# Residual input kept on chip in a ring of five input buffers, replacing the second load from DRAM

A Trainium2 kernel in raw Bass, reviewed for correctness before it was run.

## The reference

~~~python
import numpy as np
import jax
import jax.numpy as jnp
def _softmax(x, axis=-1):
    return jax.nn.softmax(x, axis=axis)
def _gelu(x):
    return jax.nn.gelu(x, approximate=True)
def _silu(x):
    return jax.nn.silu(x)
def _sigmoid(x):
    return jax.nn.sigmoid(x)
def _layernorm(x, axis=-1, eps=1e-05):
    m = jnp.mean(x, axis=axis, keepdims=True)
    v = jnp.var(x, axis=axis, keepdims=True)
    return (x - m) / jnp.sqrt(v + eps)
def _scatter_add(tgt, idx, src, axis=0):
    return tgt.at[idx].add(src)
def _segment_sum(src, seg, n):
    return jax.ops.segment_sum(src, seg, n)
kernel_name = 'mk_seq_postln_d1_jaxref_r8_4a6538'
def setup_inputs(seed: int=0):
    np.random.seed(seed)
    _w = jnp.asarray
    def _L0_attn_setup():
        import jax, jax.numpy as jnp
        import numpy as np
        D_MODEL = 128
        NUM_HEADS = 16
        HEAD_DIM = D_MODEL // NUM_HEADS
        MAX_SEQ_LEN = 256
        def _rope_tables(seq_len, head_dim):
            inv_freq = 1.0 / 10000.0 ** (jnp.arange(0, head_dim, 2, dtype=jnp.float32) / head_dim)
            pos = jnp.arange(seq_len, dtype=jnp.float32)
            freqs = jnp.einsum('i,j->ij', pos, inv_freq)
            return (jnp.cos(freqs), jnp.sin(freqs))
        def _apply_rope(x, cos_half, sin_half):
            x_even = x[..., ::2]
            x_odd = x[..., 1::2]
            rot_even = x_even * cos_half - x_odd * sin_half
            rot_odd = x_even * sin_half + x_odd * cos_half
            return jnp.stack([rot_even, rot_odd], axis=-1).reshape(x.shape)
        key = jax.random.key(seed)
        ks = jax.random.split(key, 9)
        B, S = (2, 256)
        glorot = lambda k: jax.random.normal(k, (D_MODEL, D_MODEL), dtype=jnp.float32) * (1.0 / np.sqrt(D_MODEL))
        return {'x': jax.random.normal(ks[0], (B, S, D_MODEL), dtype=jnp.float32), 'wq': glorot(ks[1]), 'bq': jnp.zeros((D_MODEL,), jnp.float32), 'wk': glorot(ks[2]), 'bk': jnp.zeros((D_MODEL,), jnp.float32), 'wv': glorot(ks[3]), 'bv': jnp.zeros((D_MODEL,), jnp.float32), 'wo': glorot(ks[4]), 'bo': jnp.zeros((D_MODEL,), jnp.float32)}
    _L0_attn_in = _L0_attn_setup()
    def _L0_ffn_setup():
        import jax, jax.numpy as jnp
        import numpy as np
        H = 128
        E = 8
        B, S = (4, 256)
        key = jax.random.key(seed)
        k1, k2, k3, k4 = jax.random.split(key, 4)
        x = jax.random.normal(k1, (B, S, H), dtype=jnp.float32)
        wg = jax.random.normal(k2, (H, E), dtype=jnp.float32) * 0.02
        W = jax.random.normal(k3, (E, H, H), dtype=jnp.float32) * 0.02
        b = jax.random.normal(k4, (E, H), dtype=jnp.float32) * 0.02
        return {'x': x, 'wg': wg, 'W': W, 'b': b}
    _L0_ffn_in = _L0_ffn_setup()
    _d = {'L0_attn_x': _L0_attn_in['x'], 'L0_attn_wq': _L0_attn_in['wq'], 'L0_attn_bq': _L0_attn_in['bq'], 'L0_attn_wk': _L0_attn_in['wk'], 'L0_attn_bk': _L0_attn_in['bk'], 'L0_attn_wv': _L0_attn_in['wv'], 'L0_attn_bv': _L0_attn_in['bv'], 'L0_attn_wo': _L0_attn_in['wo'], 'L0_attn_bo': _L0_attn_in['bo'], 'L0_ffn_wg': _L0_ffn_in['wg'], 'L0_ffn_W': _L0_ffn_in['W'], 'L0_ffn_b': _L0_ffn_in['b']}
    _x0 = _d['L0_attn_x']
    _d['L0_attn_x'] = jax.random.normal(jax.random.fold_in(jax.random.key(seed), 1), (16, 256, 128), dtype=_x0.dtype)
    del _x0
    return _d
def reference(L0_attn_x, L0_attn_wq, L0_attn_bq, L0_attn_wk, L0_attn_bk, L0_attn_wv, L0_attn_bv, L0_attn_wo, L0_attn_bo, L0_ffn_wg, L0_ffn_W, L0_ffn_b):
    def _L0_attn_ref(x, wq, bq, wk, bk, wv, bv, wo, bo):
        import jax, jax.numpy as jnp
        import numpy as np
        D_MODEL = 128
        NUM_HEADS = 16
        HEAD_DIM = D_MODEL // NUM_HEADS
        MAX_SEQ_LEN = 256
        def _rope_tables(seq_len, head_dim):
            inv_freq = 1.0 / 10000.0 ** (jnp.arange(0, head_dim, 2, dtype=jnp.float32) / head_dim)
            pos = jnp.arange(seq_len, dtype=jnp.float32)
            freqs = jnp.einsum('i,j->ij', pos, inv_freq)
            return (jnp.cos(freqs), jnp.sin(freqs))
        def _apply_rope(x, cos_half, sin_half):
            x_even = x[..., ::2]
            x_odd = x[..., 1::2]
            rot_even = x_even * cos_half - x_odd * sin_half
            rot_odd = x_even * sin_half + x_odd * cos_half
            return jnp.stack([rot_even, rot_odd], axis=-1).reshape(x.shape)
        B, S, _ = x.shape
        q = (x @ wq + bq).reshape(B, S, NUM_HEADS, HEAD_DIM)
        k = (x @ wk + bk).reshape(B, S, NUM_HEADS, HEAD_DIM)
        v = (x @ wv + bv).reshape(B, S, NUM_HEADS, HEAD_DIM)
        cos, sin = _rope_tables(S, HEAD_DIM)
        cos = cos[None, :, None, :]
        sin = sin[None, :, None, :]
        q = _apply_rope(q, cos, sin)
        k = _apply_rope(k, cos, sin)
        q = q.transpose(0, 2, 1, 3)
        k = k.transpose(0, 2, 1, 3)
        v = v.transpose(0, 2, 1, 3)
        scores = jnp.einsum('bhqd,bhkd->bhqk', q, k) / jnp.sqrt(jnp.float32(HEAD_DIM))
        causal = jnp.where(jnp.tril(jnp.ones((S, S), jnp.float32)) == 0, -1000000000.0, 0.0)
        scores = scores + causal
        attn = jax.nn.softmax(scores, axis=-1)
        out = jnp.einsum('bhqk,bhkd->bhqd', attn, v)
        out = out.transpose(0, 2, 1, 3).reshape(B, S, D_MODEL)
        return out @ wo + bo
    def _L0_ffn_ref(x, wg, W, b):
        import jax, jax.numpy as jnp
        import numpy as np
        H = 128
        E = 8
        B, S = (4, 256)
        Bb, Ss, Hh = x.shape
        Ee = wg.shape[1]
        T = Bb * Ss
        C = T // Ee
        xt = x.reshape(T, Hh)
        logits = xt @ wg
        probs = jax.nn.softmax(logits, axis=-1)
        idx = jnp.argmax(probs, axis=-1)
        mask = jax.nn.one_hot(idx, Ee, dtype=xt.dtype)
        locations = jnp.cumsum(mask, axis=0) - mask
        mask = mask * (locations < C).astype(xt.dtype)
        gate = jnp.sum(probs * mask, axis=-1)
        loc_s = jnp.sum(locations * mask, axis=-1).astype(jnp.int32)
        loc_oh = jax.nn.one_hot(loc_s, C, dtype=xt.dtype)
        dispatch = mask[:, :, None] * loc_oh[:, None, :]
        combine = gate[:, None, None] * dispatch
        exp_in = jnp.einsum('tec,th->ech', dispatch, xt)
        exp_out = jnp.einsum('ech,efh->ecf', exp_in, W) + b[:, None, :]
        out = jnp.einsum('tec,ecf->tf', combine, exp_out)
        return out.reshape(Bb, Ss, Hh)
    x = L0_attn_x
    x = _layernorm(x + _L0_attn_ref(x, L0_attn_wq, L0_attn_bq, L0_attn_wk, L0_attn_bk, L0_attn_wv, L0_attn_bv, L0_attn_wo, L0_attn_bo), axis=-1)
    x = _layernorm(x + _L0_ffn_ref(x, L0_ffn_wg, L0_ffn_W, L0_ffn_b), axis=-1)
    return x
_drawn_inputs = setup_inputs
def setup_inputs(seed=0):
    import zlib
    import numpy as np
    out = dict(_drawn_inputs(seed))
    spreads = {'L0_attn_bq': (0.0, 0.456),
     'L0_attn_bk': (0.0, 0.573),
     'L0_attn_bv': (0.0, 0.1),
     'L0_attn_bo': (0.0, 0.1)}
    factors = {'L0_ffn_b': 8.0}
    for name, (base, spread) in spreads.items():
        noise = np.random.default_rng([zlib.crc32(name.encode()), seed]).standard_normal(out[name].shape)
        drawn = base * np.exp(spread * noise) if base else spread * noise
        out[name] = jnp.asarray(drawn.astype(out[name].dtype))
    for name, factor in factors.items():
        out[name] = (out[name] * factor).astype(out[name].dtype)
    return out
~~~

## The kernel before

This version passed the check below.

Parts that the change does not touch are left out, as marked.

~~~python
import numpy as np
import concourse.bass as bass
from concourse import mybir
from contextlib import ExitStack
B, S, D = 16, 256, 128
H, HD = 16, 8
E = 8
TOK_TILES = S // 128
CAPACITY = B * S // E
PAIRS, PH = 8, 2
BLK = 64
NBLK = S // BLK
TERMS = 6
Q_PARTS, K_PARTS = ((0, 1, 2), (3, 4), (5,)), ((0, 3, 5), (1, 4), (2,))
SCORE_ROWS = PH * HD * TERMS
MAX_ROWS = 3 * (H // 2)
ONE_ROW = SCORE_ROWS + MAX_ROWS
EPS = 1e-5
NEG = -3.0e9
BIG = float(2.0 ** 100)
SCALE = float(1.0 / np.sqrt(np.float32(HD)))
SHIFT = 20.0
PARTS = 3
V_ROWS = PH * PARTS + PH
G_OUT = V_ROWS * HD
V_ROW = PAIRS * HD
CHUNKS = [((0,), (2 * h, 2 * h + 1)) for h in range(4)]
CHUNKS += [((2,), (0, 1, 2, 3)), ((2,), (4, 5, 6, 7)), ((3,), tuple(range(PAIRS)))]
CHUNKS += [((1,), (2 * h, 2 * h + 1)) for h in range(4)]
NCH = len(CHUNKS)
B_CHUNKS = [(0, (2 * h, 2 * h + 1)) for h in range(4)] + [(1, (g,)) for g in range(PAIRS)]
NB = len(B_CHUNKS)
N_FIRST = 4
LOWS = "DPADPDADPDAP"
SLOTS = 64
PE_AT = dict(
# ... lines 37 to 41 left out
ACT_AT = dict(
# ... lines 43 to 45 left out
DVE_AT = dict(
    low=(160, 163, 165, 167, 172, 174, 177, 193, 195, 205, 206, 221),
    a=(89, 91, 94, 97, 100, 105, 109, 111, 128, 134, 140), sel=(280, 290), inv=(212, 218), add=339, z1=230,
    x1=(234, 235), stats2=341, x1l=240, xl=5, vrest=104, lg=(258, 260, 263, 264, 265, 266), rope=16,
    g=(271, 274, 278, 279, 284))
POOL_AT = dict(
    low=(129, 135, 136, 139, 141, 143, 145, 146, 148, 149, 150, 192), norm=(195, 196), rs1=202, parts=80, vparts=76,
    seen=211, rot=2, rest=(5, 6, 9), out=334)
LAST_AT = [dict(e=(286, 287, 301, 307), sel=(287, 331), add=337), dict()]
CONSTS = {}
def _layout():
    at = 0
    for name, w in (("ident", 128), ("before", 128), ("cos", S), ("sin", S), ("mask_a", BLK), ("mask_b", BLK),
                    ("stacked", BLK), ("head_is", PH), ("tie", E), ("max_sel", H // 2)):
        CONSTS[name] = (at, w)
        at += w
    return at
NCONST = _layout()
# ... lines 64 to 73 left out
def b_width(k):
    return 192 if B_CHUNKS[k][0] == 0 else 448
def b_columns(k):
    return b_width(k) * len(B_CHUNKS[k][1])
def b_parts(k):
    t, groups = B_CHUNKS[k]
    blocks = ((1, 64, 64), (0, 0, 128)) if t == 0 else ((3, 192, 64), (2, 128, 128), (1, 128, 128), (0, 128, 128))
    return [(j, g, b_width(k) * i + sum(w for _, _, w in blocks[:n]), q, w)
            for i, g in enumerate(groups) for n, (j, q, w) in enumerate(blocks)]
def pv_tiles(k):
    t, groups = B_CHUNKS[k]
    blocks = (1, 0) if t == 0 else (3, 2, 1, 0)
    return [(g, j, n == 0, 256 * i + 128 * n) for i, g in enumerate(groups) for n, j in enumerate(blocks)]
def lows_of(who, k=NB):
    return LOWS[:k].count(who)
LOW_SEM = dict(D="low_dve", P="low_pool", A="low_act")
def layer_kernel(nc, x, wq, bq, wk, bk, wv, bv, wo, bo, wg, W, b, const, expert_rows, out):
    f32, fr, bf, hf = mybir.dt.float32, mybir.dt.float32r, mybir.dt.bfloat16, mybir.dt.float16
    ALU, ACT, AX = mybir.AluOpType, mybir.ActivationFunctionType, mybir.AxisListType
    x_t = x.rearrange("b (n p) d -> b p n d", p=128)
    out_t = out.rearrange("b (n p) d -> b p n d", p=128)
    shape = [B, 2, PH, HD, TERMS, PAIRS, S]
    plain = nc.dram_tensor("plain_parts", shape, bf, kind="Internal").ap()
    with ExitStack() as ctx:
        def sb(name, shape, dt=f32):
            return ctx.enter_context(nc.sbuf_tensor(name, shape, dt))
        def pb(name, shape):
            return ctx.enter_context(nc.psum_tensor(name, shape, f32))
        def sem(name):
            return ctx.enter_context(nc.semaphore(name))
# ... lines 104 to 119 left out
        high, low = sb("high", [128, NB, 512], hf), sb("low", [128, NB, 512], hf)
        we_hi, we_lo = sb("we_hi", [128, E, 128], fr), sb("we_lo", [128, E, 128], fr)
        wg_in = sb("wg_in", [128, E])
        wg_parts = sb("wg_parts", [128, 2, E], fr)
        rot_cs = sb("rot_cs", [128, 2, 2, S])
        rot_c, rot_s = rot_cs[:, 0], rot_cs[:, 1]
        rows_in = sb("rows_in", [E, E * 128])
        b_row = sb("b_row", [1, E * 128])
        route_rows = sb("route_rows", [128, E * 128], fr)
        ident_bf = sb("ident_bf", [128, 128], bf)
        mask_a_bf, mask_b_bf = sb("mask_a_bf", [128, BLK], bf), sb("mask_b_bf", [128, BLK], bf)
        stacked_bf = sb("stacked_bf", [128, BLK], bf)
        before_bf, ones_bf = sb("before_bf", [128, 128], bf), sb("ones_bf", [128, 128], bf)
        zero = sb("zero", [128, 1])
        one, minus_half = sb("one", [1, 128]), sb("minus_half", [128, 2])
        x_in = sb("x_in", [128, 2, 128])
        xt_hi = [sb(f"xt_hi{p}", [128, S], fr) for p in range(2)]
        xt_lo = [sb(f"xt_lo{p}", [128, S], fr) for p in range(2)]
        rot = sb("rot", [128, 2, S])
        rot_1, rot_2, rot_3 = (sb(f"rot_{i}", [128, 2, S], bf) for i in (1, 2, 3))
        rot_rest = sb("rot_rest", [128, 2, S])
        v_parts = sb("v_parts", [128, 2, PH, PARTS, V_ROW], bf)
        v_rest = sb("v_rest", [128, 2, 128])
        q_diag = [sb(f"q_diag{p}", [128, PAIRS, NBLK, PH, BLK], bf) for p in range(2)]
        k_plain = [sb(f"k_plain{p}", [128, PAIRS, S], bf) for p in range(2)]
        row_max = sb("row_max", [128, NBLK, PAIRS])
        max_wide, max_rest = sb("max_wide", [128, NBLK, H]), sb("max_rest", [128, NBLK, H])
        max_parts = sb("max_parts", [128, NBLK, 64], bf)
        max_rows = sb("max_rows", [2 * MAX_ROWS, S], bf)
        v_mov = [sb(f"v_mov{p}", [128, NBLK, V_ROWS, V_ROW], bf) for p in range(2)]
        k_diag = [sb(f"k_diag{p}", [128, PAIRS, NBLK, PH, BLK], bf) for p in range(2)]
        q_plain = [sb(f"q_plain{p}", [128, PAIRS, S], bf) for p in range(2)]
        pv_rows = sb("pv_rows", [128, 2, PAIRS, G_OUT])
        inv_den = sb("inv_den", [128, 2, H])
        two_parts, all_parts = sb("two_parts", [128, H, HD]), sb("all_parts", [128, H, HD])
        attn_rows = sb("attn_rows", [128, 2, 128])
        attn = sb("attn", [128, S])
        x_res, y_last = sb("x_res", [128, 2, 128]), sb("y_last", [128, 2, 128])
        z1, z2 = sb("z1", [128, 2, 128]), sb("z2", [128, 2, 128])
        x1 = [sb(f"xn{p}", [128, 2, 128]) for p in range(2)]
        minus_mean = sb("minus_mean", [128, 2])
        y_sel, y_out = sb("y_sel", [128, 2, 128]), sb("y_out", [128, 2, 128])
        st1, mv1, rs1 = sb("st1", [128, 2, 6]), sb("mv1", [128, 2, 2]), sb("rs1", [128, 2])
        st2, mv2, rs2 = sb("st2", [128, 2, 6]), sb("mv2", [128, 2, 2]), sb("rs2", [128, 2])
        x1t_hi, x1t_lo = sb("x1t_hi", [128, S], fr), sb("x1t_lo", [128, S], fr)
        logits = sb("logits", [128, 2, E])
        top, below, e_gate = sb("top", [128, 2]), sb("below", [128, 2, E]), sb("e_gate", [128, 2, E])
        e_sum, gate = sb("e_sum", [128, 2]), sb("gate", [128, 2])
        rank, first = sb("rank", [128, 2, E]), sb("first", [128, 2])
        chosen, chosen_f = sb("chosen", [128, 2, E], bf), sb("chosen_f", [128, 2, E])
        seen = sb("seen", [128, E], bf)
        gate_last = sb("gate_last", [128, 2])
        kept, n_kept, gate_kept = sb("kept", [128, 2, E]), sb("n_kept", [128, 2]), sb("gate_kept", [128, 2])
        route = sb("route", [128, S], fr)
        ps_ab = pb("ps_ab", [128, 4, 512])
        ps_a, ps_b = [ps_ab[:, i, :] for i in range(2)], [ps_ab[:, i, :] for i in range(2, 4)]
        ps_pv = pb("ps_pv", [128, PAIRS, G_OUT])
        ps_m = pb("ps_m", [128, 2, 512])
        ps_n = pb("ps_n", [128, 512])
        y_and_x = ps_n[:, 0:2 * 128].rearrange("p (t f) -> p t f", t=2)
        ps_log = ps_n[:, 0:4 * E].rearrange("p (t w e) -> p t w e", t=2, w=2)
        ps_loc = ps_n[:, 32:32 + 2 * E].rearrange("p (t e) -> p t e", t=2)
        ps_route = ps_n[0:E, 64:64 + S]
        names = []
        names += """w_loaded vw_loaded ident_loaded late_loaded tables_loaded x_loaded res_loaded parts_written
                    aops_loaded0 aops_loaded1 bops_loaded0 bops_loaded1 maxrows_loaded v_loaded
                    one_loaded stored""".split()
        names += """start_dve start_pool start_act swapped w_split consts_done bias_ps bias_done late_dve late_pe out_parted""".split()
        names += """xt_ready xh_done xl_done qk_ready roped rot_done""".split()
        names += """rot1_done rest_done rot2_done rot3_done""".split()
        names += """a_ready a_taken widened parted ex_ready maxrows_done v_ready v1_done vrest_done v2_done v3_done""".split()
        names += """b_ready exp_done subtracted low_dve low_pool low_act pv_ready""".split()
        names += """pv_copied den_done two_done all_done normed turned attn_done y_ready st1_done mv1_done ve1_done
                    rs1_done x1_done""".split()
        names += """x1t_ready x1h_done x1l_done logits_ready logits_done top_done below_done egate_done gate_sum
                    gate_done rank_done first_done chosen_done seen_done loc_ready route_done kept_done nkept_done gk_done
                    moe_ready moe_taken""".split()
        names += """z2_done st2_done mv2_done ve2_done rs2_done nm_done out_done last_done last_stored""".split()
        s_ = {name: sem(name) for name in names}
        def after(eng, name, t, per=1, k=0):
# ... lines 200 to 207 left out
        def parts_free(eng, a):
            after(eng, "parts_written", a, PARTS_WRITTEN)
        def of_seq(v, t):
            return v[t] if isinstance(t, int) else v[bass.ds(t, 1)].squeeze(0)
        def diag_block(t, g, j):
            return t[:, g, j, :, :].rearrange("p h r -> p (h r)")
        def diag_rows(t, hl):
            n = HD * TERMS
            return t[n * hl:n * hl + n, :, :, hl, :].rearrange("p g j r -> p (g j) r")
        def head_rows(parts, hl):
            return parts[hl].rearrange("d t g (j r) -> (d t) (g j) r", r=BLK)
        def max_part(i):
            return max_parts[:, :, 0:2 * MAX_ROWS].rearrange("p j (half t m) -> p j half t m", half=2, t=3)[:, :, :, i, :]
        def by_half(t):
            return t[:, :, :].rearrange("p j (half m) -> p j half m", half=2)
        def expert_bank(d, t):
            return ps_ab[:, 2 * t:2 * t + 2, :] if is_step(d, B - 1) else ps_m
        def x1_of(d, p):
            return x_res if is_step(d, B - 1) else x1[p]
        def gate_of(d):
            return gate_last if is_step(d, B - 1) else gate_kept
        def fine(buf, k):
            n = len(B_CHUNKS[k][1])
            return buf[:, k, :].rearrange("p (g x) -> p g x", g=n)[:, :, BLK:]
        def b_scores(k):
            return ps_b[k % 2][:, 0:b_columns(k)].rearrange("p (g x) -> p g x", x=b_width(k))
        def kept_probs(k):
            return probs[:, lows_of("P", k) % 2, 0:b_columns(k)].rearrange("p (g x) -> p g x", x=b_width(k))
        def low_ready(eng, c, k):
            after(eng, LOW_SEM[LOWS[k]], c, lows_of(LOWS[k]), lows_of(LOWS[k], k + 1))
        def bank_free(eng, c, k):
            if LOWS[k] == "P":
                after(eng, "exp_done", c, NB, k + 1)
            else:
                low_ready(eng, c, k)
        def is_step(s, which):
            return isinstance(s, int) and s == which
        def has(t):
            return not isinstance(t, int) or 0 <= t < B
        def maxima_bank(t, k):
            return (ps_a + ps_b)[k % 4] if is_step(t, 0) else ps_a[k % 2]
        def due(table, name, s, slot, p, half):
            at = table[name]
            for k, pos in enumerate(at if isinstance(at, tuple) else (at,)):
                for lag in range(6):
                    t = s + 2 - lag
                    where = LAST_AT[t - (B - 2)].get(name) if isinstance(t, int) and B - 2 <= t < B else None
                    place = pos if where is None else where[k] if isinstance(where, tuple) else where
                    if place == SLOTS * lag + slot and has(t):
                        yield k, t, (p + lag) % 2, half(2 - lag)
        block = ctx.enter_context(nc.Block())
        def all_steps(eng, step):
            for s in range(-2, B + 2):
                step(s, s % 2, lambda o: (s + o) // 2)
        W_LOADED, VW_LOADED, LATE_LOADED = 4 * 16, 3 * 16, 5 * 16
        PARTS_WRITTEN, OPS_LOADED = 2 * TERMS * 16, (1 + PH) * 16
        @block.sync
        def _(sp):
            sp.dma_start(cst[:, 0:128], const[:, 0:128]).then_inc(s_["ident_loaded"], 16)
            sp.dma_start(x_in[:, :, :], of_seq(x_t, 0)).then_inc(s_["x_loaded"], 16)
            for i, wa, ba in ((0, wq, bq), (2, wk, bk)):
                sp.dma_start(w_in[:, i, :], wa).then_inc(s_["w_loaded"], 16)
                sp.dma_start(bias_rows[:, i, :], ba.rearrange("(o n) -> o n", o=1)).then_inc(s_["w_loaded"], 16)
            sp.dma_start(w_in[:, 4, :], wv).then_inc(s_["vw_loaded"], 16)
            for i, a in ((4, bv), (5, bo)):
                sp.dma_start(bias_rows[:, i, :], a.rearrange("(o n) -> o n", o=1)).then_inc(s_["vw_loaded"], 16)
            sp.dma_start(cst[:, 128:NCONST], const[:, 128:NCONST]).then_inc(s_["tables_loaded"], 16)
            w = s_["late_loaded"]
            sp.dma_start(w_exp[:, :, :], W.rearrange("e f h -> f e h")).then_inc(w, 16)
            sp.dma_start(wo_in[:, :], wo).then_inc(w, 16)
            sp.dma_start(wg_in[:, :], wg).then_inc(w, 16)
            sp.dma_start(b_row[:, :], b.rearrange("(o e) f -> o (e f)", o=1)).then_inc(w, 16)
            sp.dma_start(rows_in[:, :], expert_rows[0:E, :]).then_inc(w, 16)
            def load_b(b, p):
                kp, qp = of_seq(plain, b)[1], of_seq(plain, b)[0]
                sp.dma_start(q_plain[p][0:SCORE_ROWS, :, :], qp.rearrange("h d t g x -> (h d t) g x"))\
                    .then_inc(s_[f"bops_loaded{p}"], 16)
                for hl in range(PH):
                    sp.dma_start(diag_rows(k_diag[p], hl), head_rows(kp, hl)).then_inc(s_[f"bops_loaded{p}"], 16)
            def step(s, p, half):
                n, a, b, c, d, e = s + 2, s + 1, s, s - 1, s - 2, s - 3
                q = 1 - p
                if has(n) and not is_step(s, -2):
                    after(sp, "xt_ready", n)
                    sp.dma_start(x_in[:, :, :], of_seq(x_t, n)).then_inc(s_["x_loaded"], 16)
                if has(d):
                    after(sp, "y_ready", d)
                    sp.dma_start(x_res[:, :, :], of_seq(x_t, d)).then_inc(s_["res_loaded"], 16)
                if has(a):
                    def write(src, part, done):
                        after(sp, done, a, 1, 1)
                        for qk, taus in ((0, Q_PARTS[part]), (1, K_PARTS[part])):
                            for tau in taus:
                                sp.dma_start(of_seq(plain, a)[qk, :, :, tau].rearrange("h d g x -> (h d) (g x)"),
                                             src[:, qk, :]).then_inc(s_["parts_written"], 16)
                    if not (is_step(s, -1) or is_step(s, 0)):
                        write(rot_1, 0, "rot1_done")
                    write(rot_2, 1, "rot2_done")
                    write(rot_3, 2, "rot3_done")
                    after(sp, "parts_written", a, PARTS_WRITTEN, PARTS_WRITTEN)
                    qp, kp = of_seq(plain, a)[0], of_seq(plain, a)[1]
                    if is_step(s, -1) or is_step(s, 0):
                        sp.wait_ge(s_["start_pool"], 1 + 2 * a)
# ... lines 311 to 315 left out
                    if is_step(s, -1) or is_step(s, 0):
                        if is_step(s, -1):
                            sp.wait_ge(s_["start_act"], 1)
                        else:
                            sp.wait_ge(s_["start_pool"], 4)
                        sp.dma_start(words(q_plain[q][ONE_ROW:ONE_ROW + 1, :, :].rearrange("p g x -> p (g x)")),
                                     expert_rows[E:E + 1, :]).then_inc(s_["one_loaded"], 16)
                        load_b(a, q)
                if has(b) and not (is_step(s, 0) or is_step(s, 1)):
                    after(sp, "pv_ready", b - 2, NB, NB)
                    load_b(b, p)
                if has(b):
                    if is_step(s, 0):
                        sp.wait_ge(s_["start_pool"], 5)
# ... lines 330 to 338 left out
            for t in range(2):
                sp.wait_ge(s_["last_done"], t + 1)
                sp.dma_start(of_seq(out_t, B - 1)[:, t, :], y_last[:, t, :]).then_inc(s_["last_stored"], 16)
        @block.gpsimd
        def _(pool):
# ... lines 344 to 348 left out
            def output(e):
# ... lines 350 to 359 left out
                after(pool, "out_done", e, 1, 1)
                pool.dma_start(of_seq(out_t, e), y_out[:, :, :]).then_inc(s_["stored"], 16)
            def normalise(d, t):
                parts = pv_rows[:, t, :, 0:PH * PARTS * HD].rearrange("p g (h i x) -> p g h i x", h=PH, i=PARTS)
# ... lines 364 to 397 left out
            def step(s, p, half):
                for slot in range(SLOTS):
# ... lines 400 to 445 left out
                    for k, n, _, _ in due(POOL_AT, "rest", *now):
# ... lines 447 to 453 left out
                        elif k == 1:
                            after(pool, "rest_done", n, 1, 1)
                            pool.tensor_copy(rot_2[:, :, :], rot_rest[:, :, :]).then_inc(s_["rot2_done"], 1)
                        else:
                            after(pool, "rot2_done", n, 1, 1)
                            pool.tensor_tensor(rot_3[:, :, :], rot_rest[:, :, :], rot_2[:, :, :], ALU.subtract)\
# ... lines 460 to 469 left out
        def _(act):
            def mark_heads(p):
                act.wait_ge(s_["tables_loaded"], 16)
                if p == 0:
                    act.wait_ge(s_["start_act"], 1)
                else:
                    act.wait_ge(s_["start_pool"], 4)
                rows = slice(SCORE_ROWS, ONE_ROW + 1)
# ... lines 478 to 483 left out
            def copy_products(c, t):
                after(act, "pv_ready", c, NB, NB if t else N_FIRST)
                after(act, "normed", c, 2, t - 1)
                act.activation(pv_rows[:, t, :, :], ps_pv[:, :, :], ACT.Copy).then_inc(s_["pv_copied"], 1)
            def write_part_1(n):
                after(act, "rot1_done", n, 1, 1)
                for qk, taus in ((0, Q_PARTS[0]), (1, K_PARTS[0])):
                    for tau in taus:
                        act.dma_start(of_seq(plain, n)[qk, :, :, tau].rearrange("h d g x -> (h d) (g x)"),
                                      rot_1[:, qk, :]).then_inc(s_["parts_written"], 16)
            def narrow_tables():
                act.wait_ge(s_["tables_loaded"], 16)
                for to, name in ((ident_bf, "ident"), (mask_a_bf, "mask_a"), (mask_b_bf, "mask_b"), (stacked_bf, "stacked"),
                                 (before_bf, "before")):
                    act.activation(to[:, :], C(name), ACT.Copy)
                act.activation(minus_ident[:, :], C("ident"), ACT.Copy, scale=-1.0).then_inc(s_["consts_done"], 1)
            act.wait_ge(s_["start_dve"], 1)
            act.activation(words(k_diag[0][:, :, :, :, :].rearrange("p g j h r -> p (g j h r)")),
# ... lines 502 to 504 left out
            def step(s, p, half):
                for slot in range(SLOTS):
# ... lines 507 to 521 left out
                    for _, d, _, _ in due(ACT_AT, "attn", *now):
                        after(act, "turned", d, 1, 1)
                        act.activation(attn[:, :], ps_n[:, 0:S], ACT.Copy).then_inc(s_["attn_done"], 1)
                    for _, d, _, _ in due(ACT_AT, "x1h", *now):
                        after(act, "x1t_ready", d, 1, 1)
                        act.activation(x1t_hi[:, :], ps_n[:, 0:S], ACT.Copy).then_inc(s_["x1h_done"], 1)
                    for _, n, pn, _ in due(ACT_AT, "xh", *now):
                        after(act, "xt_ready", n, 1, 1)
                        after(act, "v_ready", n - 2, 1, 1)
                        act.activation(xt_hi[pn][:, :], ps_m[:, 1, 0:S], ACT.Copy).then_inc(s_["xh_done"], 1)
                        if is_step(n, 0):
                            narrow_tables()
# ... lines 534 to 573 left out
        def _(dve):
            dve.memset(zero[:, :], 0.0).then_inc(s_["start_dve"], 1)
            dve.memset(one[:, :], 1.0)
            dve.wait_ge(s_["w_loaded"], W_LOADED)
            for i in (0, 2):
                for t, rows in ((w_in, 128), (bias_rows, 1)):
# ... lines 580 to 601 left out
            def split_wv():
                dve.wait_ge(s_["vw_loaded"], VW_LOADED)
                as_drawn_v = w_in[:, 4, :].rearrange("p (g h d) -> p g h d", g=PAIRS, h=PH)
                dve.tensor_copy(head_first(w_hi[:, 4, :]), as_drawn_v).then_inc(s_["w_split"], 1)
# ... lines 606 to 608 left out
                dve.wait_ge(s_["bias_ps"], 1)
                dve.tensor_copy(bias_cols[:, :], ps_n[:, 0:5]).then_inc(s_["bias_done"], 1)
                dve.wait_ge(s_["bias_done"], 1)
                dve.wait_ge(s_["tables_loaded"], 16)
            def split_first():
                dve.wait_ge(s_["roped"], 1)
# ... lines 615 to 621 left out
            def start_late():
# ... lines 623 to 633 left out
                for i in range(PARTS):
                    dve.memset(rows_1[32 * i:32 * i + 1, :], 1.0)
                dve.tensor_copy(out_rows[0:1, :], ps_n[0:1, 0:128]).then_inc(s_["out_parted"], 1)
                dve.wait_ge(s_["out_parted"], 1)
                dve.tensor_tensor(out_rest[:, :], ps_n[0:1, 0:128], out_rows[0:1, :], ALU.subtract)\
# ... lines 639 to 645 left out
            def start_last():
                dve.memset(ones_bf[:, :], 1.0)
                dve.memset(route[:, :].bitcast(f32), 1.0)
                dve.wait_ge(s_["late_loaded"], LATE_LOADED)
                dve.tensor_copy(wg_parts[:, 0, :], wg_in[:, :])
                dve.wait_ge(s_["start_pool"], 2)
# ... lines 652 to 687 left out
            def step(s, p, half):
                for slot in range(SLOTS):
# ... lines 690 to 730 left out
                    for _, b, _, _ in due(DVE_AT, "vrest", *now):
                        after(dve, "v1_done", b, 1, 1)
                        after(dve, "v3_done", b)
                        dve.tensor_tensor(v_rest[:, :, :].rearrange("p t (h x) -> p t h x", h=PH),
                                          ps_m[:, 0, 0:256].rearrange("p (t h x) -> p t h x", t=2, h=PH),
                                          v_parts[:, :, :, 0, :], ALU.subtract).then_inc(s_["vrest_done"], 1)
                    for k, d, _, _ in due(DVE_AT, "lg", *now):
# ... lines 738 to 753 left out
                        elif k == 4:
                            after(dve, "rank_done", d, 1, 1)
                            dve.tensor_reduce(first[:, :], rank[:, :, :], AX.X, ALU.max).then_inc(s_["first_done"], 1)
                        else:
                            after(dve, "first_done", d, 1, 1)
                            after(dve, "seen_done", d, 2)
# ... lines 760 to 763 left out
                    for _, n, _, _ in due(DVE_AT, "rope", *now):
# ... lines 765 to 768 left out
                        for i in range(2):
                            dve.scalar_tensor_tensor(out=rot_c[:, i, :], in0=ps_m[:, 0, S * i:S * i + S],
                                                     scalar=bias_cols[:, 2 * i:2 * i + 1], in1=C("cos"),
                                                     op0=ALU.add, op1=ALU.mult)
                            last = dve.scalar_tensor_tensor(out=rot_s[:, i, :], in0=ps_m[:, 1, S * i:S * i + S],
                                                            scalar=bias_cols[:, 2 * i + 1:2 * i + 2], in1=C("sin"),
                                                            op0=ALU.add, op1=ALU.mult)
# ... lines 776 to 782 left out
                    for k, d, _, _ in due(DVE_AT, "g", *now):
# ... lines 784 to 794 left out
                        elif k == 3:
                            after(dve, "gate_sum", d, 1, 1)
                            dve.reciprocal(gate[:, :], e_sum[:, :]).then_inc(s_["gate_done"], 1)
                        else:
                            after(dve, "nkept_done", d, 1, 1)
                            after(dve, "gate_done", d, 1, 1)
# ... lines 801 to 807 left out
            for t in range(2):
                dve.tensor_scalar(y_last[:, t, :], z1[:, t, :], mv1[:, t, 0:1], rs1[:, t:t + 1],
                                  ALU.subtract, ALU.mult).then_inc(s_["last_done"], 1)
        @block.tensor
        def _(pe):
            pe.wait_ge(s_["ident_loaded"], 16)
            def turn_bias():
                pe.wait_ge(s_["swapped"], 2)
                pe.wait_ge(s_["vw_loaded"], VW_LOADED)
                for i in range(5):
                    row = bias_turned[0:1, i, :] if i < 4 else bias_rows[0:1, 4, :]
                    mm = pe.matmul(ps_n[:, i:i + 1], row, one[0:1, 0:1], start=(i == 0), stop=True,
                                   skip_group_check=True)
                mm.then_inc(s_["bias_ps"], 1)
            def start_late():
                pe.wait_ge(s_["late_loaded"], LATE_LOADED)
                pe.wait_ge(s_["roped"], 2)
                pe.wait_ge(s_["bias_done"], 1)
                for e in range(E):
                    mm = pe.transpose(ps_m[:, e // 4, 128 * (e % 4):128 * (e % 4) + 128], w_exp[:, e, :], C("ident"))
                mm.then_inc(s_["late_pe"], 1)
                pe.wait_ge(s_["late_dve"], 1)
                pe.matmul(ps_n[:, 0:128], bv_wide[:, :], wo_in[:, :], start=True, stop=False)
                pe.matmul(ps_n[:, 0:128], one[0:1, :], bias_rows[0:1, 5, :], start=False, stop=True).then_inc(s_["late_pe"], 1)
                pe.wait_ge(s_["late_dve"], 5)
            def three(out, st, mv, start, stop):
# ... lines 834 to 845 left out
            def experts(d, t, h):
                if h == 0 and t == 0:
                    if has(d + 4):
                        after(pe, "roped", d + 4, 1, 1)
                    else:
                        after(pe, "vrest_done", d + 2, 1, 1)
                elif h == 0:
# ... lines 853 to 877 left out
            def step(s, p, half):
                for slot in range(SLOTS):
# ... lines 880 to 899 left out
                    for k, t, at, turn in due(PE_AT, "a", *now):
                        if k == 0:
                            if is_step(t, 0):
                                pe.wait_ge(s_["consts_done"], 1)
                            after(pe, f"aops_loaded{at}", turn, OPS_LOADED, OPS_LOADED)
                        after(pe, "a_taken", t, NCH, max(k - (3 if is_step(t, 0) else 1), 0))
                        masks_a(maxima_bank(t, k), CHUNKS[k])
                        for j, g, col in parts_of(CHUNKS[k]):
# ... lines 908 to 926 left out
                    for _, b, _, _ in due(PE_AT, "ex", *now):
# ... lines 928 to 930 left out
                        for i in range(NBLK // 2):
                            mm = pe.matmul(ps_n[:, BLK * i:BLK * i + BLK],
                                           max_parts[:, 2 * i:2 * i + 2, :].rearrange("p i m -> p (i m)"), stacked_bf[:, :],
                                           start=(i == 0), stop=True, skip_group_check=True)
                        mm.then_inc(s_["ex_ready"], 1)
                    for k, d, _, _ in due(PE_AT, "e", *now):
                        if not is_step(d, B - 1):
                            experts(d, k // 2, k % 2)
                    for _, d, _, _ in due(PE_AT, "turn", *now):
                        after(pe, "normed", d, 2, 2)
                        after(pe, "maxrows_done", d + 2)
                        for t in range(2):
                            mm = pe.transpose(ps_n[:, 128 * t:128 * t + 128], attn_rows[:, t, :], C("ident"))
                        mm.then_inc(s_["turned"], 1)
                    for _, d, _, _ in due(PE_AT, "y", *now):
                        after(pe, "attn_done", d, 1, 1)
                        for t in range(2):
                            pe.matmul(ps_n[:, 128 * t:128 * t + 128], attn[:, 128 * t:128 * t + 128], wo_in[:, :],
                                      start=(t == 0), stop=False, skip_group_check=True)
                            pe.matmul(ps_n[:, 128 * t:128 * t + 128], rows_1[:, :], out_rows[:, :],
                                      start=False, stop=False, skip_group_check=True)
                        after(pe, "res_loaded", d, 16, 16)
                        for t in range(2):
                            mm = pe.matmul(ps_n[:, 128 * t:128 * t + 128], C("ident"), x_res[:, t, :],
                                           start=False, stop=True, skip_group_check=True)
                        mm.then_inc(s_["y_ready"], 1)
                    for _, d, pd, _ in due(PE_AT, "x1t", *now):
                        after(pe, "x1_done", d, 2, 2)
                        for t in range(2):
                            mm = pe.transpose(ps_n[:, 128 * t:128 * t + 128], x1_of(d, pd)[:, t, :], C("ident"))
                        mm.then_inc(s_["x1t_ready"], 1)
                    for _, b, pb_, _ in due(PE_AT, "v", *now):
                        if is_step(b, 0):
                            pe.wait_ge(s_["w_split"], 4)
                        after(pe, "moe_taken", b - 3, 2, 2)
                        for t in range(2):
                            tok = slice(128 * t, 128 * t + 128)
                            mm = three(ps_m[:, 0, tok], (xt_hi[pb_][:, tok], xt_lo[pb_][:, tok]),
                                       (w_hi[:, 4, :], w_lo[:, 4, :]), t == 0, t == 1)
                        mm.then_inc(s_["v_ready"], 1)
                    for _, n, _, _ in due(PE_AT, "xt", *now):
                        after(pe, "x_loaded", n, 16, 16)
                        if is_step(n, 1):
                            pe.wait_ge(s_["roped"], 1)
                        after(pe, "moe_taken", n - 5, 2, 2)
                        for t in range(2):
                            mm = pe.transpose(ps_m[:, 1, 128 * t:128 * t + 128], x_in[:, t, :], C("ident"))
                        mm.then_inc(s_["xt_ready"], 1)
                    for _, n, pn, _ in due(PE_AT, "qk", *now):
                        if is_step(n, 0):
                            turn_bias()
                        after(pe, "xl_done", n, 1, 1)
                        after(pe, "vrest_done", n - 2, 1, 1)
                        if is_step(n, 0):
                            pe.wait_ge(s_["w_split"], 2)
                        for i in range(2):
                            for o in range(2):
                                mm = three(ps_m[:, o, S * i:S * i + S], (w_hi[:, 2 * i + o, :], w_lo[:, 2 * i + o, :]),
                                           (xt_hi[pn][:, :], xt_lo[pn][:, :]), i == 0, i == 1)
                        mm.then_inc(s_["qk_ready"], 1)
                        if is_step(n, 1):
                            start_late()
# ... lines 993 to 1003 left out
                    for _, d, _, _ in due(PE_AT, "loc", *now):
# ... lines 1005 to 1011 left out
                        for t in range(2):
                            mm = pe.transpose(ps_route[:, 128 * t:128 * t + 128], chosen_f[:, t, :], C("ident"))
                        mm.then_inc(s_["loc_ready"], 1)
                        if is_step(d, B - 1):
                            last_experts(d)
            all_steps(pe, step)
def constants():
# ... lines 1019 to 1022 left out
    p = np.arange(128)
    put("ident", np.eye(128))
    put("before", (p[:, None] < p[None, :]))
    inv_freq = (np.float32(1) / np.float32(10000) ** (np.arange(0, HD, 2, dtype=np.float32) / np.float32(HD))).astype(np.float32)
# ... lines 1027 to 1042 left out
_INS = ['L0_attn_x', 'L0_attn_wq', 'L0_attn_bq', 'L0_attn_wk', 'L0_attn_bk', 'L0_attn_wv', 'L0_attn_bv', 'L0_attn_wo',
        'L0_attn_bo', 'L0_ffn_wg', 'L0_ffn_W', 'L0_ffn_b']
def kernel(**inputs):
# ... lines 1046 to 1056 left out
    for name, a in arrays.items():
        args.append(nc.dram_tensor(name, a.shape, _mybir.dt.from_np(a.dtype), kind="ExternalInput").ap())
    args.append(nc.dram_tensor("out_0_dram", (B, S, D), _mybir.dt.float32, kind="ExternalOutput").ap())
# ... lines 1060 to 1063 left out
~~~

## The change

Each sequence's input was loaded twice: once into `x_in` for the transpose feeding Q, K and V, and again into `x_res` for the residual added in `y`. The change makes `x_in` a ring of `KEPT = 5` buffers, so the residual matmul reads the copy already on chip. The second load, its buffer and `res_loaded` are removed. The load of sequence n now waits for the `y` of sequence n - 5, the previous owner of its slot, and the last sequence's `x1` borrows a retired ring slot.

~~~diff
--- before.py
+++ after.py
@@ -10,8 +10,9 @@
 PAIRS, PH = 8, 2
 BLK = 64
 NBLK = S // BLK
 TERMS = 6
+KEPT = 5
 Q_PARTS, K_PARTS = ((0, 1, 2), (3, 4), (5,)), ((0, 3, 5), (1, 4), (2,))
 SCORE_ROWS = PH * HD * TERMS
 MAX_ROWS = 3 * (H // 2)
 ONE_ROW = SCORE_ROWS + MAX_ROWS
@@ -131,9 +132,9 @@
         stacked_bf = sb("stacked_bf", [128, BLK], bf)
         before_bf, ones_bf = sb("before_bf", [128, 128], bf), sb("ones_bf", [128, 128], bf)
         zero = sb("zero", [128, 1])
         one, minus_half = sb("one", [1, 128]), sb("minus_half", [128, 2])
-        x_in = sb("x_in", [128, 2, 128])
+        x_in = [sb(f"x_in{i}", [128, 2, 128]) for i in range(KEPT)]
         xt_hi = [sb(f"xt_hi{p}", [128, S], fr) for p in range(2)]
         xt_lo = [sb(f"xt_lo{p}", [128, S], fr) for p in range(2)]
         rot = sb("rot", [128, 2, S])
         rot_1, rot_2, rot_3 = (sb(f"rot_{i}", [128, 2, S], bf) for i in (1, 2, 3))
@@ -153,9 +154,9 @@
         inv_den = sb("inv_den", [128, 2, H])
         two_parts, all_parts = sb("two_parts", [128, H, HD]), sb("all_parts", [128, H, HD])
         attn_rows = sb("attn_rows", [128, 2, 128])
         attn = sb("attn", [128, S])
-        x_res, y_last = sb("x_res", [128, 2, 128]), sb("y_last", [128, 2, 128])
+        y_last = sb("y_last", [128, 2, 128])
         z1, z2 = sb("z1", [128, 2, 128]), sb("z2", [128, 2, 128])
         x1 = [sb(f"xn{p}", [128, 2, 128]) for p in range(2)]
         minus_mean = sb("minus_mean", [128, 2])
         y_sel, y_out = sb("y_sel", [128, 2, 128]), sb("y_out", [128, 2, 128])
@@ -180,9 +181,9 @@
         ps_log = ps_n[:, 0:4 * E].rearrange("p (t w e) -> p t w e", t=2, w=2)
         ps_loc = ps_n[:, 32:32 + 2 * E].rearrange("p (t e) -> p t e", t=2)
         ps_route = ps_n[0:E, 64:64 + S]
         names = []
-        names += """w_loaded vw_loaded ident_loaded late_loaded tables_loaded x_loaded res_loaded parts_written
+        names += """w_loaded vw_loaded ident_loaded late_loaded tables_loaded x_loaded parts_written
                     aops_loaded0 aops_loaded1 bops_loaded0 bops_loaded1 maxrows_loaded v_loaded
                     one_loaded stored""".split()
         names += """start_dve start_pool start_act swapped w_split consts_done bias_ps bias_done late_dve late_pe out_parted""".split()
         names += """xt_ready xh_done xl_done qk_ready roped rot_done""".split()
@@ -222,9 +223,9 @@
             return t[:, :, :].rearrange("p j (half m) -> p j half m", half=2)
         def expert_bank(d, t):
             return ps_ab[:, 2 * t:2 * t + 2, :] if is_step(d, B - 1) else ps_m
         def x1_of(d, p):
-            return x_res if is_step(d, B - 1) else x1[p]
+            return x_in[(B - 2) % KEPT] if is_step(d, B - 1) else x1[p]
         def gate_of(d):
             return gate_last if is_step(d, B - 1) else gate_kept
         def fine(buf, k):
             n = len(B_CHUNKS[k][1])
@@ -263,9 +264,9 @@
         PARTS_WRITTEN, OPS_LOADED = 2 * TERMS * 16, (1 + PH) * 16
         @block.sync
         def _(sp):
             sp.dma_start(cst[:, 0:128], const[:, 0:128]).then_inc(s_["ident_loaded"], 16)
-            sp.dma_start(x_in[:, :, :], of_seq(x_t, 0)).then_inc(s_["x_loaded"], 16)
+            sp.dma_start(x_in[0][:, :, :], of_seq(x_t, 0)).then_inc(s_["x_loaded"], 16)
             for i, wa, ba in ((0, wq, bq), (2, wk, bk)):
                 sp.dma_start(w_in[:, i, :], wa).then_inc(s_["w_loaded"], 16)
                 sp.dma_start(bias_rows[:, i, :], ba.rearrange("(o n) -> o n", o=1)).then_inc(s_["w_loaded"], 16)
             sp.dma_start(w_in[:, 4, :], wv).then_inc(s_["vw_loaded"], 16)
@@ -287,13 +288,10 @@
             def step(s, p, half):
                 n, a, b, c, d, e = s + 2, s + 1, s, s - 1, s - 2, s - 3
                 q = 1 - p
                 if has(n) and not is_step(s, -2):
-                    after(sp, "xt_ready", n)
-                    sp.dma_start(x_in[:, :, :], of_seq(x_t, n)).then_inc(s_["x_loaded"], 16)
-                if has(d):
-                    after(sp, "y_ready", d)
-                    sp.dma_start(x_res[:, :, :], of_seq(x_t, d)).then_inc(s_["res_loaded"], 16)
+                    after(sp, "y_ready", n - KEPT + 1)
+                    sp.dma_start(x_in[n % KEPT][:, :, :], of_seq(x_t, n)).then_inc(s_["x_loaded"], 16)
                 if has(a):
                     def write(src, part, done):
                         after(sp, done, a, 1, 1)
                         for qk, taus in ((0, Q_PARTS[part]), (1, K_PARTS[part])):
@@ -948,11 +946,10 @@
                             pe.matmul(ps_n[:, 128 * t:128 * t + 128], attn[:, 128 * t:128 * t + 128], wo_in[:, :],
                                       start=(t == 0), stop=False, skip_group_check=True)
                             pe.matmul(ps_n[:, 128 * t:128 * t + 128], rows_1[:, :], out_rows[:, :],
                                       start=False, stop=False, skip_group_check=True)
-                        after(pe, "res_loaded", d, 16, 16)
                         for t in range(2):
-                            mm = pe.matmul(ps_n[:, 128 * t:128 * t + 128], C("ident"), x_res[:, t, :],
+                            mm = pe.matmul(ps_n[:, 128 * t:128 * t + 128], C("ident"), x_in[d % KEPT][:, t, :],
                                            start=False, stop=True, skip_group_check=True)
                         mm.then_inc(s_["y_ready"], 1)
                     for _, d, pd, _ in due(PE_AT, "x1t", *now):
                         after(pe, "x1_done", d, 2, 2)
@@ -973,9 +970,9 @@
                         if is_step(n, 1):
                             pe.wait_ge(s_["roped"], 1)
                         after(pe, "moe_taken", n - 5, 2, 2)
                         for t in range(2):
-                            mm = pe.transpose(ps_m[:, 1, 128 * t:128 * t + 128], x_in[:, t, :], C("ident"))
+                            mm = pe.transpose(ps_m[:, 1, 128 * t:128 * t + 128], x_in[n % KEPT][:, t, :], C("ident"))
                         mm.then_inc(s_["xt_ready"], 1)
                     for _, n, pn, _ in due(PE_AT, "qk", *now):
                         if is_step(n, 0):
                             turn_bias()
~~~

## The check

The check is the build for the chip, then a run in the instruction-level simulator with its race detector on. The run must end, and the outputs must be finite and agree with the reference within bounds. The ways it can end:

A. it passes
B. a data race: two accesses to the same memory (SBUF, PSUM or DRAM) that nothing orders, a PSUM bank conflict among them
C. a semaphore race: a wait that different increments can meet, or an increment or clear that is not ordered with a wait and can change what the wait sees
D. deadlock or hang: instructions wait on each other for ever, whether the build finds the cycle, the simulator stops, or the run times out
E. NaN or inf turns up in an output or on the way
F. wrong values: finite, but they differ from the reference by more than the check allows
G. a read of memory that was never written or still holds another tile's data, or an access out of bounds
H. the build refuses the kernel: no space, an operand or instruction that the hardware rules do not allow, or a check of the builder such as low-precision accumulation
I. the chip stops the program with an error

## The review, before the run

The lines defining `after` are not shown. In the waits that the change touches, its uses fix its meaning as a wait for `t * per + k`, skipped when that is not positive; `after(pe, "moe_taken", n - 5, 2, 2)` at n = 0 needs the skip.

**Slot reuse.** Load n writes `x_in[n % KEPT]`, last owned by n - 5. `after(sp, "y_ready", n - KEPT + 1)` waits for n - 4, which means `y` of 0..n-5 is complete. The transpose of n - 5 comes earlier in PE order. Five slots are enough and the index is right. Safe.

**Residual read.** `y` for d reads `x_in[d % KEPT]`. PE already waited for that load in `xt`, and load d + 5 overwrites the slot only after `y_ready` reaches d + 1. Dropping `res_loaded` loses no ordering, provided the `xt` wait really proves that load d landed.

**Last `x1`.** `x1_of` gives `x_in[14 % 5]`, slot 4, for d = 15. Its last load is n = 14, since n = 19 does not exist. The write follows z1 of 15, hence the sixteenth `y_ready`, and so `y(14)`. Safe.

**Deadlock.** DVE's `z1=230` and Pool's `norm=(195, 196)` bracket `y` in lag 3, so PE runs `y(n-5)` in step n - 4. The transpose of n is due in step n - 2. SP's new wait looks only backwards. No cycle.

**Space and build.** Five 1 KiB-per-partition buffers replace two, adding 3 KiB. The visible buffers come to roughly 145 KiB and the hidden ones should fit under about 208 KiB. Shapes and dtypes of the transposes and matmuls are unchanged.

**Numerics.** The residual has the same bytes as before. No new unwritten read appears.

**Counts on `x_loaded`.** This place deserves the least trust. All five slots share one semaphore. PE's wait is `after(pe, "x_loaded", n, 16, 16)`, a threshold of 16(n + 1).

Previously `after(sp, "xt_ready", n)` held load n until transpose n - 1 had run. That transpose had itself waited for 16n, so at most one load was in flight. Every threshold could be met only by the intended increment.

That wait is gone:
- Load 0 is issued in the SP prologue, which contains no wait.
- Step -2 issues nothing on SP.
- Step -1 issues load 1 with `y_ready` at 1 - 5 + 1 = -3, so there is no wait.
- Loads 0 and 1 are therefore in flight together, each adding 16 to `x_loaded`.
- PE's first wait is for 16. Load 1's increments, or a mixture from both loads, can meet it while `x_in[0]` is incomplete.

Later trips may have the same hole. Between loads n and n + 1, SP waits for `rot2_done`, `rot3_done` and `parts_written` of sequence n - 1. Those prove transpose n - 1 ran, which proves loads 0..n-1. The `y_ready` wait concerns a sequence further back. If nothing else shows that load n has landed, load n + 1 may be outstanding with load n when PE waits for 16(n + 1).

Issue from the same SP queue does not repair this. The Trainium skill's page "DMA: Bandwidth & Descriptors" says completion is not FIFO per issuing engine and asks for one semaphore per in-flight slot. The kernel follows that elsewhere: `aops_loaded0/1` and `bops_loaded0/1` are split by parity. Batch semaphores such as `w_loaded` and `late_loaded` are waited on at their full total.

In a timed run load 0 will normally finish first, so wrong values are unlikely. A detector that asks which increments can satisfy a wait should object at the first `xt`. It might instead report an unordered DMA write and PE read of `x_in`. It would pass if it treats DMAs of one queue as completing in order.

Chances: A 15%, B 9%, C 70%, D 2%, E 0.5%, F 1%, G 1%, H 1%, I 0.5%.

Forecast: C.

## The result

The version failed with a semaphore race.

~~~text
SemaphoreRace: SP (I-67) increments semaphore 105:x_loaded from 16 to 32 and is not ordered after PE (I-4889)'s wait for it >= 16, which can be met by SP (I-53) (incremented it to 16) and also by this update: on hardware the wait may pass after either.
~~~

## The repair

A later version passed the same check. Against the failing version:

~~~diff
--- before.py
+++ after.py
@@ -218,19 +218,19 @@
         def head_rows(parts, hl):
             return parts[hl].rearrange("d t g (j r) -> (d t) (g j) r", r=BLK)
         def max_part(i):
             return max_parts[:, :, 0:2 * MAX_ROWS].rearrange("p j (half t m) -> p j half t m", half=2, t=3)[:, :, :, i, :]
         def by_half(t):
             return t[:, :, :].rearrange("p j (half m) -> p j half m", half=2)
         def expert_bank(d, t):
             return ps_ab[:, 2 * t:2 * t + 2, :] if is_step(d, B - 1) else ps_m
         def x1_of(d, p):
-            return x_in[(B - 2) % KEPT] if is_step(d, B - 1) else x1[p]
+            return x_in[(B - 1) % KEPT] if is_step(d, B - 1) else x1[p]
         def gate_of(d):
             return gate_last if is_step(d, B - 1) else gate_kept
         def fine(buf, k):
             n = len(B_CHUNKS[k][1])
             return buf[:, k, :].rearrange("p (g x) -> p g x", g=n)[:, :, BLK:]
         def b_scores(k):
             return ps_b[k % 2][:, 0:b_columns(k)].rearrange("p (g x) -> p g x", x=b_width(k))
         def kept_probs(k):
             return probs[:, lows_of("P", k) % 2, 0:b_columns(k)].rearrange("p (g x) -> p g x", x=b_width(k))
@@ -283,18 +283,19 @@
                 kp, qp = of_seq(plain, b)[1], of_seq(plain, b)[0]
                 sp.dma_start(q_plain[p][0:SCORE_ROWS, :, :], qp.rearrange("h d t g x -> (h d t) g x"))\
                     .then_inc(s_[f"bops_loaded{p}"], 16)
                 for hl in range(PH):
                     sp.dma_start(diag_rows(k_diag[p], hl), head_rows(kp, hl)).then_inc(s_[f"bops_loaded{p}"], 16)
             def step(s, p, half):
                 n, a, b, c, d, e = s + 2, s + 1, s, s - 1, s - 2, s - 3
                 q = 1 - p
                 if has(n) and not is_step(s, -2):
+                    after(sp, "xt_ready", n)
                     after(sp, "y_ready", n - KEPT + 1)
                     sp.dma_start(x_in[n % KEPT][:, :, :], of_seq(x_t, n)).then_inc(s_["x_loaded"], 16)
                 if has(a):
                     def write(src, part, done):
                         after(sp, done, a, 1, 1)
                         for qk, taus in ((0, Q_PARTS[part]), (1, K_PARTS[part])):
                             for tau in taus:
                                 sp.dma_start(of_seq(plain, a)[qk, :, :, tau].rearrange("h d g x -> (h d) (g x)"),
                                              src[:, qk, :]).then_inc(s_["parts_written"], 16)
~~~

## Which parts matter

Each of these was run through the same check:

- only the part of the repair at lines 227 to 227 (from `return x_in[(B - 2) % KEPT] if is_step(d, B - 1) else x1[p]`) of the failing version: failed with a semaphore race, as before
- only the part of the repair at lines 292 to 292 (from `after(sp, "y_ready", n - KEPT + 1)`) of the failing version: passed the check

## Why

All five slots of `x_in` count their loads on one semaphore, `x_loaded`. PE waits for it in the `xt` branch with `after(pe, "x_loaded", n, 16, 16)`. The body of `after` is left out, but its uses and the tool's message agree on a threshold of 16n + 16, so sequence 0 waits for 16.

That threshold is sound only if load 1 cannot add anything before load 0 has landed. Before the change, `after(sp, "xt_ready", n)` ensured this. Load n waited for n transposes, and transpose n - 1 follows PE's wait for 16n. The change put `after(sp, "y_ready", n - KEPT + 1)` in its place, which protects the reuse of a slot and does not show that PE's wait for 16n has passed.

The first trips on SP go as follows:

1. The prologue issues load 0, `sp.dma_start(x_in[0][:, :, :], of_seq(x_t, 0))`, which is to take `x_loaded` from 0 to 16. This is I-53.
2. Thirteen more transfers follow: four on `w_loaded`, three on `vw_loaded`, one on `tables_loaded` and five on `late_loaded`.
3. Step -2 skips the load because of `not is_step(s, -2)`. In step -1, n is 1 and the `y_ready` argument is 1 - 5 + 1 = -3, so there is no wait.
4. Load 1 is issued and is to take `x_loaded` from 16 to 32. If each call takes one number, 53 + 14 = 67, which is the I-67 of the message.

PE's wait for 16 is I-4889. Nothing makes I-67 follow it. Both transfers can be in flight together, and 16 may then be made up of increments from either. The message says exactly this: the wait "can be met by SP (I-53) (incremented it to 16) and also by this update".

The repair puts `after(sp, "xt_ready", n)` back in front of the `y_ready` wait. For n = 1, SP waits for one transpose, which PE issues after I-4889. In general, the increment from 16n to 16n + 16 now comes after every wait for 16n or less. At most one input load is outstanding, so a count of 16n + 16 does prove that loads 0 to n landed. This cures the fault and does not merely silence the check.

The `y_ready` wait states the condition for reusing a slot, that `y` of sequence n - 5 has finished reading it. On the placement given in the review, PE runs that `y` in step n - 4 and transpose n - 1 no earlier than step n - 3, so `xt_ready` may already imply it; the lines that place them on PE are left out. A version without it was not run.

The other line of the repair, which moves the last `x1` from slot 14 % 5 = 4 to slot 15 % 5 = 0, has nothing to do with the failure. Alone it failed with a semaphore race as before, while the `xt_ready` line alone passed with slot 4 kept.

A separate semaphore for each slot, with PE waiting on the count of its own slot, would also keep two loads apart and let them overlap. That was not run.

The evidence does not settle whether the detector would also have reported later pairs of loads, or a data race on `x_in`, since only this one message is shown.

## On a chip

It could do harm: PE might transpose `x_in[0]` before all of load 0 has landed and produce wrong values, though no chip run shows how often. This rests on the Trainium skill's page "DMA: Bandwidth & Descriptors", which says that completion is not FIFO per issuing engine and reports stale data on trn2 when two DMAs in flight shared one semaphore.

## The review in hindsight

The review chose C and named the right pair of loads and the right wait. The deciding step was to ask what else the removed line did: "Previously `after(sp, "xt_ready", n)` held load n until transpose n - 1 had run." It then put numbers on the first trips. `y_ready` at 1 - 5 + 1 = -3 gives no wait, so loads 0 and 1 are both in flight against a threshold of 16. The message reports the same pair.

It did not let the correct slot arithmetic close the matter. Slot reuse was found safe, and the counting on `x_loaded` was examined separately. Its finding that slot 4 was safe for the last `x1` is borne out by the run that passed with that slot kept. No real flaw shows.

## What to carry to other kernels

When one buffer becomes a ring, the wait that used to guard the buffer may also have been the only thing keeping a single DMA in flight on its semaphore. Before removing such a wait, take each threshold on that semaphore and list every increment that can arrive before the wait passes, starting with the first trips, where the new slot waits do nothing. Two DMAs in flight on one counting semaphore make a partial count ambiguous even when one engine issues both. Either hold each load until the wait on the one before it has passed, or give each slot in flight its own semaphore and check its thresholds in the same way.
